# DLRM tower with bilinear embedding interactions and a three-layer perceptron

A Trainium2 kernel in raw Bass, and a series of changes to it. Each change is traced through the code, then its result is given.

Ten positions of four fields take the first ten slots of `xt`. Four positions come from 36 rounds of one-hot matmuls on the Tensor engine, which the Scalar engine rebuilds and counts in `x_out`; six come from indirect gathers that the Vector engine transposes and counts in `turned`. For each of 49 units the Tensor engine multiplies a position by its pair matrices into one of three `y_ps` slots per half, the Vector engine multiplies by the partner rows (`prod_done`), and selector matmuls add the products into `z_ps`. Finished blocks go to `z_t`, the first layer is interleaved with later units through `t_ps`, the Pool engine adds its partial results, and two small layers follow. Counting semaphores order all engines, while the sync queue loads weights and builds the mixed rows of the diagonal units by DMA.

## The inputs

The reference program's inputs, by name, type and shape:

~~~text
dense_ctx: float32 [512, 16]
ids: int32 [512, 40]
tbl_0: float32 [12500, 32]
tbl_1: float32 [1000, 32]
tbl_2: float32 [12500, 32]
tbl_3: float32 [1000, 32]
tbl_4: float32 [12500, 32]
tbl_5: float32 [1000, 32]
tbl_6: float32 [1250, 32]
tbl_7: float32 [12500, 32]
tbl_8: float32 [1250, 32]
tbl_9: float32 [1000, 32]
tbl_10: float32 [1250, 32]
tbl_11: float32 [125000, 32]
tbl_12: float32 [12500, 32]
tbl_13: float32 [1250, 32]
tbl_14: float32 [125000, 32]
tbl_15: float32 [12500, 32]
tbl_16: float32 [12500, 32]
tbl_17: float32 [1000, 32]
tbl_18: float32 [1250, 32]
tbl_19: float32 [1000, 32]
tbl_20: float32 [12500, 32]
tbl_21: float32 [1000, 32]
tbl_22: float32 [12500, 32]
tbl_23: float32 [1000, 32]
tbl_24: float32 [1000, 32]
tbl_25: float32 [1250, 32]
tbl_26: float32 [12500, 32]
tbl_27: float32 [1250, 32]
tbl_28: float32 [1250, 32]
tbl_29: float32 [1000, 32]
tbl_30: float32 [125000, 32]
tbl_31: float32 [125000, 32]
tbl_32: float32 [12500, 32]
tbl_33: float32 [12500, 32]
tbl_34: float32 [1250, 32]
tbl_35: float32 [125000, 32]
tbl_36: float32 [125000, 32]
tbl_37: float32 [1250, 32]
tbl_38: float32 [1000, 32]
tbl_39: float32 [1250, 32]
W_top1: float32 [796, 512]
b_top1: float32 [512]
W_top2: float32 [512, 256]
b_top2: float32 [256]
W_top3: float32 [256, 1]
L0_rec_bilinear_matrices: float32 [780, 32, 32]
~~~

## The kernel

This version passes the check below.

~~~python
from contextlib import ExitStack
import numpy as np
import concourse.bass as bass
from concourse import mybir
F32 = mybir.dt.float32
I32 = mybir.dt.int32
I16 = mybir.dt.int16
U16 = mybir.dt.uint16
U8 = mybir.dt.uint8
BF16 = mybir.dt.bfloat16
ALU = mybir.AluOpType
ACT = mybir.ActivationFunctionType
P = 128
BATCH, FIELDS, DIM, DENSE = 512, 40, 32, 16
BT = BATCH // P
G = P // DIM
GROUPS = FIELDS // G
COUPLES = GROUPS // 2
SPLIT = (3, 0)
UNITS = GROUPS * GROUPS // 2 - 1
PER_BLOCK = DIM // G
BLOCKS = -(-UNITS // PER_BLOCK)
FIRST_UNITS = UNITS - (BLOCKS - 1) * PER_BLOCK
N1, N2 = 512, 256
M1, M2 = N1 // P, N2 // P
FIELD = [
    [1, 3, 5, 9], [17, 19, 21, 23], [0, 2, 4, 7], [6, 8, 10, 13], [12, 15, 16, 20],
    [18, 25, 27, 28], [22, 26, 32, 33], [11, 14, 30, 31], [35, 36, 24, 29], [38, 34, 37, 39],
]
HOT_POS = [0, 1, 3, 5]
HOT_ROWS = [8, 8, 10, 10]
HOTS = len(HOT_POS)
MAX_ROWS = max(HOT_ROWS)
ROUND = [(o, r) for o in range(HOTS) for r in range(HOT_ROWS[o])]
GATHER_POS = [t for t in range(GROUPS) if t not in HOT_POS]
GATHERS = len(GATHER_POS)
CHUNKS = BATCH // DIM
UNIT = []
for c in range(COUPLES):
    UNIT += [(t, u) for t in (2 * c, 2 * c + 1) for u in range(2 * c) if (t, u) != SPLIT]
    UNIT += [(2 * c, 2 * c), (2 * c + 1, 2 * c + 1)]
FREE_ROW = [1, 0, 1, 2, 3]
STARS = [
    [None, "a0 a2 a3 b0", "a0 a3 b0 b1", "a0 b0 b1 b2", "a0 b1 b2 b3", "a0 a1 b2 b3", "a0 a1 a2 b3", "a0 a1 a2 a3"],
    ["a1 a2 a3 b0", None, "a1 a3 b0 b1", "a1 b0 b1 b2", "a1 b1 b2 b3", "a0 a1 b2 b3", "a0 a1 a2 b3", "a0 a1 a2 a3"],
    ["a1 a2 a3 b0", "a2 a3 b0 b1", None, "a2 b0 b1 b2", "a2 b1 b2 b3", "a0 a2 b2 b3", "a0 a1 a2 b3", "a0 a1 a2 a3"],
    ["a3 b0 b1 b2", "a0 a3 b0 b1", "a0 a1 a3 b0", None, "a3 b1 b2 b3", "a2 a3 b2 b3", "a1 a2 a3 b3", "a0 a1 a2 a3"],
]
MIX_RING = 2
def leaves(g, s):
    star = STARS[FREE_ROW[g // 2]][G * (g % 2) + s]
    return star and [(g - g % 2 + "ab".index(v[0]), int(v[1])) for v in star.split()]
def mix_row(g, s):
    free = FREE_ROW[g // 2]
    return s - (s > free) if g % 2 == 0 else s
def mix_slot(g, s):
    return GROUPS + 3 * (g % (2 * MIX_RING)) + mix_row(g, s)
def partner(t, u, s):
    if t != u:
        return t
    if t % 2 == 0 and s == FREE_ROW[t // 2]:
        return SPLIT[0] if t > 0 else t
    if t % 2 == 1 and s == G - 1:
        return t ^ 1
    return mix_slot(t, s)
def moving(t, u, s):
    return SPLIT[1] if t == u and 0 < t and t % 2 == 0 and s == FREE_ROW[t // 2] else u
def place(t, u, s):
    return s ^ int(partner(t, u, s & ~1) > partner(t, u, s | 1))
def mix_pieces(g):
    pieces = []
    for s in range(G):
        if leaves(g, s) is None or (g % 2 == 1 and s == G - 1):
            continue
        for jj, (source, q) in enumerate(leaves(g, s)):
            if jj > 0 and pieces[-1][2] == source and pieces[-1][3] + pieces[-1][4] == q:
                pieces[-1][4] += 1
            else:
                pieces.append([mix_slot(g, s), jj, source, q, 1])
    return pieces
HEAD_AFTER = 2
W1_EARLY = 5
Y_SLOTS = 3
PROD_UNITS = 4
LAG = 2
WARM = 14
HOT_RING = 6
UPPER_LEAD = 2
BY_SCALAR = {14: 0, 33: 1}
ONES_RING = 2
EARLY_UNIT = {31: 0, 35: 1}
PIECE_RING = 2
HOT_BANK = [(0, 1), (2, 3), (4, 5), (6, 7)]
MAT_CHUNKS = [2, 2, 4, 4, 6, 6, 8, 8, 9]
MAT0 = [sum(MAT_CHUNKS[:c]) for c in range(len(MAT_CHUNKS) + 1)]
SEL_COLS = DIM - G
LATE_BLOCK = BLOCKS - 2
LATE_PARTS = (2, 3)
L1_HALF = BATCH // 2
L1_STEP = [(b, m) for b in range(BLOCKS - 1) for m in range(M1) if b < LATE_BLOCK or m not in LATE_PARTS]
LATE_SLOT = [(2 * UNITS - 3 + n) % Y_SLOTS for n in range(Y_SLOTS)]
LATE_BANK = [2 * LATE_SLOT[1], 2 * LATE_SLOT[1] + 1, 2 * LATE_SLOT[0], 2 * LATE_SLOT[0] + 1]
LATE_READ = [2 * UNITS - 1, 2 * UNITS - 1, 2 * UNITS - 2, 2 * UNITS - 2]
L2_BANK = [2 * LATE_SLOT[2], 2 * LATE_SLOT[2] + 1]
QUARTERS = 4
AFTER = {
    "l1": list(range(5, UNITS)),
    "turn": [2, 7, 17, 23, 31, 39],
}
def place_of(k):
    if k < FIRST_UNITS:
        return 0, k
    b, r = divmod(k - FIRST_UNITS, PER_BLOCK)
    return b + 1, r
def last_unit(b):
    return FIRST_UNITS + b * PER_BLOCK - 1
def schedule():
    steps = []
    for k in range(UNITS + LAG):
        if k < UNITS:
            steps.append(("unit", k))
        if k >= LAG:
            steps.append(("sum", k - LAG))
            b, r = place_of(k - LAG)
            if k - LAG == last_unit(b):
                steps.append(("z", b))
        steps += [("l1", n) for n, after in enumerate(AFTER["l1"]) if after == k]
    return steps
def picked(o):
    return sum(HOT_ROWS[:o + 1])
def first_round(o):
    return sum(HOT_ROWS[:o])
def bass_dlrm_tower(nc, ids, rows, hot_ids, numbers, negatives, hot_tables, dense, mats, w1, b1, w2, b2, w3, select, out):
    steps = schedule()
    def x_there(engine, t):
        if t in HOT_POS:
            engine.wait_ge(x_out, 2 * HOT_POS.index(t) + 2)
        else:
            engine.wait_ge(turned, GATHER_POS.index(t) + 1)
    vector_rounds = [j for j in range(len(ROUND)) if j not in BY_SCALAR]
    scalar_rounds = [j for j in range(len(ROUND)) if j in BY_SCALAR]
    with ExitStack() as ctx:
        def sb(name, shape, dt=F32):
            return ctx.enter_context(nc.sbuf_tensor(name, shape, dt))
        def ps(name, shape, dt=F32):
            return ctx.enter_context(nc.psum_tensor(name, shape, dt))
        def sem(name):
            return ctx.enter_context(nc.semaphore(name))
        ids_sb = sb("ids_sb", [P, 2, GATHERS * CHUNKS], I32)
        row = sb("row", [P, GATHERS * CHUNKS], I32)
        x_rows = sb("x_rows", [P, GATHERS, CHUNKS, DIM])
        xt = sb("xt", [P, GROUPS + 3 * 2 * MIX_RING, BATCH])
        m_sb = sb("m_sb", [P, UNITS, P])
        prod = sb("prod", [P, PROD_UNITS, G, BATCH])
        z_t = sb("z_t", [P, BLOCKS, BATCH])
        y = sb("y", [P, P])
        w2_sb = sb("w2_sb", [P, M1, N2])
        w3_sb = sb("w3_sb", [P, M2, DIM])
        b1_sb = sb("b1_sb", [P, M1])
        b2_sb = sb("b2_sb", [P, M2])
        sel = sb("sel", [P, SEL_COLS + DIM])
        hot_id = sb("hot_id", [P, HOTS, G * BATCH], I16)
        number = sb("number", [P, HOTS, MAX_ROWS])
        negative = sb("negative", [P, len(BY_SCALAR) + 1])
        hot = sb("hot", [P, HOT_RING, G, BATCH], BF16)
        table = sb("table", [P, HOTS, G, MAX_ROWS * DIM])
        plane = sb("plane", [P, PIECE_RING, 2, G, MAX_ROWS * DIM], BF16)
        layer_cols = hot_id[:].rearrange("p o c -> p (o c)").bitcast(F32)
        h1 = layer_cols[:, 0:M1 * BATCH].rearrange("p (m b) -> p m b", m=M1)
        h2 = layer_cols[:, M1 * BATCH:(M1 + M2) * BATCH].rearrange("p (c b) -> p c b", c=M2)
        weight_cols = table[:].rearrange("p o f c -> p (o f c)")
        w1_sb = weight_cols[:, 0:BLOCKS * N1].rearrange("p (b n) -> p b n", b=BLOCKS)
        hot_cols = hot[:].rearrange("p n f c -> p (n f c)").bitcast(F32)
        plane_cols = plane[:].rearrange("p n s f c -> p (n s f c)").bitcast(F32)
        row_cols = x_rows[:].rearrange("p g c d -> p (g c d)")
        part_sb = [None, hot_cols[:, 0:M1 * BATCH], hot_cols[:, M1 * BATCH:2 * M1 * BATCH], plane_cols[:, 0:M1 * BATCH],
                   row_cols[:, 0:M1 * BATCH], row_cols[:, M1 * BATCH:(M1 + 2) * BATCH]]
        part_free = [None, None, None, None, 4, 6]
        def ones(j):
            if j in BY_SCALAR:
                n = 2 * (scalar_rounds.index(j) % ONES_RING)
                return z_t[:, 1 + n:3 + n, :].rearrange("p b c -> p (b c)").bitcast(BF16).rearrange(
                    "p (f c) -> p f c", f=G)
            return hot[:, vector_rounds.index(j) % HOT_RING, :, :]
        def upper(words):
            return words.bitcast(BF16).rearrange("p f (c two) -> p f c two", two=2)[:, :, :, 1]
        def low_byte(words, n):
            return words.bitcast(U8).rearrange("p f (c four) -> p f c four", four=4)[:, :, :, n]
        def halves(words, dt):
            return words.bitcast(dt).rearrange("p (b two) -> p b two", two=2)
        y_ps = ps("y_ps", [P, 2 * Y_SLOTS, BATCH])
        z_ps = ps("z_ps", [P, BATCH])
        t_ps = ps("t_ps", [P, BATCH])
        def hot_bank(o, which):
            n = HOT_BANK[o][which]
            return y_ps[:, n, :] if n < 2 * Y_SLOTS else (z_ps[:] if n == 2 * Y_SLOTS else t_ps[:])
        ids_in = sem("ids_in")
        cleared = sem("cleared")
        ones_half = sem("ones_half")
        ones_done = sem("ones_done")
        row_done = sem("row_done")
        number_in = sem("number_in")
        negative_in = sem("negative_in")
        hot_id_in = [sem(f"hot_id_in{o}") for o in range(HOTS)]
        table_in = [sem(f"table_in{o}") for o in range(HOTS)]
        sel_in = sem("sel_in")
        w1_in = sem("w1_in")
        w1_rest_in = sem("w1_rest_in")
        head_in = sem("head_in")
        gathered = [sem(f"gathered{g}") for g in range(GATHERS)]
        mats_in = [sem(f"mats_in{c}") for c in range(len(MAT_CHUNKS))]
        plane_done = [sem(f"plane_done{o}") for o in range(HOTS)]
        hot_done = sem("hot_done")
        hot_used = sem("hot_used")
        turned = sem("turned")
        mixed = [sem(f"mixed{g}") for g in range(GROUPS)]
        part_done = sem("part_done")
        joined = sem("joined")
        x_out = sem("x_out")
        t_out = sem("t_out")
        y_done = sem("y_done")
        prod_done = sem("prod_done")
        sum_done = sem("sum_done")
        z_out = sem("z_out")
        dense_there = sem("dense_there")
        z_last = sem("z_last")
        l1_done = sem("l1_done")
        l1_added = sem("l1_added")
        l1_out = sem("l1_out")
        l2_done = sem("l2_done")
        l2_out = sem("l2_out")
        l3_done = sem("l3_done")
        y_out = sem("y_out")
        stored = sem("stored")
        block = ctx.enter_context(nc.Block())
        @block.gpsimd
        def _(pool):
            pool.wait_ge(ids_in, 16)
            nc.gpsimd.tensor_tensor(row[:], ids_sb[:, 0, :], ids_sb[:, 1, :], ALU.add).then_inc(row_done, 1)
            pool.wait_ge(row_done, 1)
            for g in range(GATHERS):
                for c in range(CHUNKS):
                    n = g * CHUNKS + c
                    pool.indirect_dma_start(out=x_rows[:, g, c, :], out_offset=None, in_=rows,
                                            in_offset=bass.IndirectOffsetOnAxis(ap=row[:, n:n + 1], axis=0)
                                            ).then_inc(gathered[g], 16)
            for n, (b, m) in enumerate(L1_STEP):
                if b > 0:
                    pool.wait_ge(t_out, n + 1)
                    if b > 1:
                        pool.wait_ge(joined, L1_STEP.index((b - 1, m)) - M1 + 1)
                    nc.gpsimd.tensor_tensor(h1[:, m, :], part_sb[b][:, m * BATCH:(m + 1) * BATCH], h1[:, m, :],
                                            ALU.add).then_inc(joined, 1)
        @block.sync
        def _(sp):
            def load_mats(c):
                sp.dma_start(m_sb[:, MAT0[c]:MAT0[c + 1], :], mats[:, MAT0[c]:MAT0[c + 1], :]).then_inc(mats_in[c], 16)
            def load_hot_ids(o):
                sp.dma_start(hot_id[:, o, :], hot_ids[:, o, :]).then_inc(hot_id_in[o], 16)
            def load_tables(o):
                cols = slice(0, HOT_ROWS[o] * DIM)
                sp.dma_start(table[:, o, :, cols], hot_tables[:, o, :, cols]).then_inc(table_in[o], 16)
            sp.dma_start(ids_sb[:], ids).then_inc(ids_in, 16)
            load_hot_ids(0)
            load_tables(0)
            load_hot_ids(1)
            load_tables(1)
            load_hot_ids(2)
            load_tables(2)
            load_hot_ids(3)
            load_tables(3)
            for c in range(len(MAT_CHUNKS)):
                load_mats(c)
            sp.dma_start(b1_sb[:], b1).then_inc(head_in, 16)
            sp.dma_start(b2_sb[:], b2).then_inc(head_in, 16)
            sp.dma_start(w3_sb[:], w3).then_inc(head_in, 16)
            for g in range(GROUPS):
                if g == HEAD_AFTER:
                    sp.dma_start(w1_sb[:, 0:W1_EARLY, :], w1[:, 0:W1_EARLY, :]).then_inc(w1_in, 16)
                    sp.wait_ge(hot_used, len(ROUND))
                    sp.dma_start(w1_sb[:, W1_EARLY:, :], w1[:, W1_EARLY:, :]).then_inc(w1_rest_in, 16)
                    sp.dma_start(w2_sb[:], w2).then_inc(head_in, 16)
                if g >= 2 * MIX_RING:
                    sp.wait_ge(prod_done, 2 * UNIT.index((g - 2 * MIX_RING, g - 2 * MIX_RING)) + 2)
                x_there(sp, g)
                x_there(sp, g ^ 1)
                for slot, jj, source, q, n in mix_pieces(g):
                    sp.dma_start(xt[jj * DIM:(jj + n) * DIM, slot, :],
                                 xt[q * DIM:(q + n) * DIM, source, :]).then_inc(mixed[g], 16)
            sp.wait_ge(y_out, 1)
            sp.dma_start(out.rearrange("(q b) o -> q (b o)", q=QUARTERS), y[0:P:DIM, :]).then_inc(stored, 16)
            sp.wait_ge(stored, 16)
        @block.scalar
        def _(act):
            act.dma_start(number[:], numbers).then_inc(number_in, 16)
            act.dma_start(negative[:], negatives).then_inc(negative_in, 16)
            act.dma_start(sel[:], select).then_inc(sel_in, 16)
            def make_planes(o):
                pieces = 2 if o == 0 else 1
                n = HOT_ROWS[o] * DIM // pieces
                act.wait_ge(table_in[o], 16)
                if o >= PIECE_RING:
                    act.wait_ge(hot_used, picked(o - PIECE_RING))
                for piece in range(pieces):
                    cols = slice(piece * n, (piece + 1) * n)
                    for byte in (1, 0):
                        nc.scalar.activation(plane[:, o % PIECE_RING, byte, :, cols], low_byte(table[:, o, :, :], byte)[:, :, cols],
                                             ACT.Copy, scale=256.0 if byte else 1.0).then_inc(plane_done[o], 1)
            def make_ones(j):
                o, r = ROUND[j]
                n = scalar_rounds.index(j)
                act.wait_ge(hot_id_in[o], 16)
                act.wait_ge(negative_in, 16)
                columns = ones(j).rearrange("p f b -> p (f b)")
                nc.scalar.activation(columns, hot_id[:, o, :], ACT.Abs, bias=negative[:, n:n + 1]).then_inc(ones_half, 1)
                act.wait_ge(ones_half, n + 1)
                nc.scalar.activation(columns, columns, ACT.Relu, bias=negative[:, len(BY_SCALAR):],
                                     scale=-1.0).then_inc(ones_done, 1)
            def rebuild(o):
                words = xt[:, HOT_POS[o], :]
                act.wait_ge(hot_used, picked(o))
                nc.scalar.activation(halves(words, BF16)[:, :, 1], hot_bank(o, 0), ACT.Copy).then_inc(x_out, 1)
                nc.scalar.activation(halves(words, U16)[:, :, 0], hot_bank(o, 1), ACT.Copy).then_inc(x_out, 1)
            make_planes(0)
            make_planes(1)
            make_ones(scalar_rounds[0])
            rebuild(0)
            make_planes(2)
            rebuild(1)
            make_planes(3)
            make_ones(scalar_rounds[1])
            rebuild(2)
            rebuild(3)
            for what, k in steps:
                if what == "l1" and k % 2 == 1:
                    b, m = L1_STEP[k // 2]
                    act.wait_ge(part_done, k // 2 + 1)
                    if b == 0:
                        if m == 0:
                            act.wait_ge(head_in, 16 * 4)
                        nc.scalar.activation(h1[:, m, :], t_ps[:], ACT.Identity, bias=b1_sb[:, m:m + 1]).then_inc(t_out, 1)
                    else:
                        if m == 0 and part_free[b]:
                            act.wait_ge(turned, part_free[b])
                        nc.scalar.activation(part_sb[b][:, m * BATCH:(m + 1) * BATCH], t_ps[:], ACT.Copy).then_inc(t_out, 1)
                if what == "z" and k < BLOCKS - 1:
                    act.wait_ge(sum_done, last_unit(k) + 1)
                    nc.scalar.activation(z_t[:, k, :], z_ps[:], ACT.Copy).then_inc(z_out, 1)
                    if k == 0:
                        act.wait_ge(z_out, 1)
                        for q in range(G):
                            act.dma_start(z_t[(q + 1) * DIM - G:(q + 1) * DIM, 0, :],
                                          dense[q * G:(q + 1) * G, :]).then_inc(dense_there, 16)
            for m in range(M1):
                act.wait_ge(l1_added, m + 1)
                nc.scalar.activation(h1[:, m, :], h1[:, m, :], ACT.Relu).then_inc(l1_out, 1)
            for c in range(M2):
                act.wait_ge(l2_done, c + 1)
                nc.scalar.activation(h2[:, c, :], y_ps[:, L2_BANK[c], :], ACT.Relu,
                                     bias=b2_sb[:, c:c + 1]).then_inc(l2_out, 1)
            act.wait_ge(l3_done, 1)
            nc.scalar.activation(y[:], t_ps[:, 0:P], ACT.Copy).then_inc(y_out, 1)
        @block.vector
        def _(dve):
            nc.vector.memset(prod[:, 0, 0, :], 0.0).then_inc(cleared, 1)
            dve.wait_ge(number_in, 16)
            for k in range(len(ROUND)):
                o, r = ROUND[k]
                if r == 0:
                    dve.wait_ge(hot_id_in[o], 16)
                if k not in BY_SCALAR:
                    n = vector_rounds.index(k)
                    if n >= HOT_RING:
                        dve.wait_ge(hot_used, vector_rounds[n - HOT_RING] + 1)
                    nc.vector.tensor_scalar(ones(k).rearrange("p f b -> p (f b)"), hot_id[:, o, :],
                                            number[:, o, r:r + 1], None, ALU.is_equal).then_inc(hot_done, 1)
            for k in range(UNITS):
                for g in [g for g, before in enumerate(AFTER["turn"]) if before == k]:
                    t = GATHER_POS[g]
                    dve.wait_ge(gathered[g], 16 * CHUNKS)
                    nc.vector.transpose(xt[:, t, :], x_rows[:, g, :, :].rearrange("p c d -> p (c d)")).then_inc(turned, 1)
                t, u = UNIT[k]
                if u != t and all(v == w or v != t for v, w in UNIT[:k]):
                    x_there(dve, t)
                if u == t:
                    dve.wait_ge(mixed[t], 16 * len(mix_pieces(t)))
                    x_there(dve, t ^ 1)
                    pairs = [sorted(partner(t, u, s) for s in (2 * half, 2 * half + 1)) for half in range(2)]
                    partners = [xt[:, low:high + 1:high - low, :] for low, high in pairs]
                else:
                    partners = [xt[:, t, :].unsqueeze(1).to_broadcast([P, 2, BATCH])] * 2
                for half in range(2):
                    slot = (2 * k + half) % Y_SLOTS
                    dve.wait_ge(y_done, 2 * k + half + 1)
                    if half == 0 and k >= PROD_UNITS:
                        dve.wait_ge(sum_done, k - PROD_UNITS + 1)
                    nc.vector.tensor_tensor(prod[:, k % PROD_UNITS, 2 * half:2 * half + 2, :],
                                            y_ps[:, 2 * slot:2 * slot + 2, :], partners[half],
                                            ALU.mult).then_inc(prod_done, 1)
            dve.wait_ge(sum_done, UNITS)
            nc.vector.tensor_copy(z_t[:, BLOCKS - 1, :], z_ps[:]).then_inc(z_last, 1)
            for m in range(M1):
                dve.wait_ge(joined, L1_STEP.index((LATE_BLOCK - (m in LATE_PARTS), m)) - M1 + 1)
                dve.wait_ge(l1_done, m + 1)
                nc.vector.tensor_tensor(h1[:, m, :], y_ps[:, LATE_BANK[m], :], h1[:, m, :], ALU.add).then_inc(l1_added, 1)
        @block.tensor
        def _(pe):
            chunks_seen = 0
            def by_columns(bank, weights, columns, start, stop):
                for q in range(G):
                    last = nc.tensor.matmul(bank[q * DIM:(q + 1) * DIM, :], weights[:, q * DIM:(q + 1) * DIM], columns,
                                            start=start, stop=stop, skip_group_check=True)
                return last
            def late_blocks():
                for m in LATE_PARTS:
                    pe.wait_ge(prod_done, LATE_READ[m])
                    by_columns(y_ps[:, LATE_BANK[m], :], w1_sb[:, LATE_BLOCK, m * P:(m + 1) * P], z_t[:, LATE_BLOCK, :],
                               True, False)
            def first_steps(k):
                nonlocal chunks_seen
                t, u = UNIT[k]
                if MAT0[chunks_seen] <= k:
                    pe.wait_ge(mats_in[chunks_seen], 16)
                    chunks_seen += 1
                if all(w != u for _, w in UNIT[:k]):
                    x_there(pe, u)
                for s in range(G):
                    half = 2 * k + s // 2
                    slot = half % Y_SLOTS
                    if s % 2 == 0 and half >= Y_SLOTS:
                        pe.wait_ge(prod_done, half - Y_SLOTS + 1)
                    elif s % 2 == 0:
                        pe.wait_ge(x_out, 2 * half + 2)
                    rows = slice(s * DIM, (s + 1) * DIM)
                    last = nc.tensor.matmul(y_ps[:, 2 * slot + place(t, u, s) % 2, :], m_sb[rows, k, :], xt[rows, moving(t, u, s), :],
                                            start=True, stop=True)
                    if s % 2 == 1:
                        last.then_inc(y_done, 1)
            pe.wait_ge(cleared, 1)
            zeros = prod[:, 0, 0, :].bitcast(BF16)
            for _ in range(WARM):
                nc.tensor.matmul(y_ps[:, 0, :], zeros[:, BATCH:BATCH + P], zeros[:, 0:BATCH], start=True, stop=True)
            def pick(j, piece, bank, first, last):
                o, r = ROUND[j]
                for f in range(G):
                    done = nc.tensor.matmul(bank[f * DIM:(f + 1) * DIM, :], piece[:, f, r * DIM:(r + 1) * DIM], ones(j)[:, f, :],
                                            start=first, stop=last, skip_group_check=True)
                return done
            for j in range(len(ROUND) + UPPER_LEAD):
                if j in EARLY_UNIT:
                    first_steps(EARLY_UNIT[j])
                if j < len(ROUND):
                    o, r = ROUND[j]
                    if j in BY_SCALAR:
                        pe.wait_ge(ones_done, scalar_rounds.index(j) + 1)
                    else:
                        pe.wait_ge(hot_done, vector_rounds.index(j) + 1)
                    if r == 0:
                        pe.wait_ge(table_in[o], 16)
                    pick(j, upper(table[:, o, :, :]), hot_bank(o, 0), r == 0, r == HOT_ROWS[o] - 1)
                if j >= UPPER_LEAD:
                    o, r = ROUND[j - UPPER_LEAD]
                    if r == 0:
                        pe.wait_ge(plane_done[o], 2)
                    if o == 0 and r == HOT_ROWS[0] // 2:
                        pe.wait_ge(plane_done[o], 4)
                    pick(j - UPPER_LEAD, plane[:, o % PIECE_RING, 1, :, :], hot_bank(o, 1), r == 0, False)
                    pick(j - UPPER_LEAD, plane[:, o % PIECE_RING, 0, :, :], hot_bank(o, 1), False,
                         r == HOT_ROWS[o] - 1).then_inc(hot_used, 1)
            for what, k in steps:
                if what == "l1":
                    n, half = divmod(k, 2)
                    b, m = L1_STEP[n]
                    if half == 0:
                        if n == 0:
                            pe.wait_ge(w1_in, 16)
                            pe.wait_ge(x_out, 2 * HOTS)
                            pe.wait_ge(dense_there, 16 * G)
                        else:
                            pe.wait_ge(t_out, n)
                        if (b, m) == (W1_EARLY, 0):
                            pe.wait_ge(w1_rest_in, 16)
                        pe.wait_ge(z_out, b + 1)
                    part = slice(half * L1_HALF, (half + 1) * L1_HALF)
                    last = by_columns(t_ps[:, part], w1_sb[:, b, m * P:(m + 1) * P], z_t[:, b, part], True, True)
                    if half == 1:
                        last.then_inc(part_done, 1)
                if what == "unit":
                    if k not in EARLY_UNIT.values():
                        first_steps(k)
                if what == "sum":
                    b, r = place_of(k)
                    first = r == 0
                    if k == 0:
                        pe.wait_ge(sel_in, 16)
                        pe.wait_ge(x_out, 2 * HOTS)
                    if r == 0 and b >= 1:
                        pe.wait_ge(z_out, b)
                    pe.wait_ge(prod_done, 2 * k + 2)
                    window = sel[:, SEL_COLS - G * r:SEL_COLS - G * r + DIM]
                    for s in range(G):
                        last = nc.tensor.matmul(z_ps[s * DIM:(s + 1) * DIM, :], window, prod[:, k % PROD_UNITS, place(*UNIT[k], s), :],
                                                start=first, stop=(k == last_unit(b)), skip_group_check=True)
                    last.then_inc(sum_done, 1)
            late_blocks()
            pe.wait_ge(z_last, 1)
            for m in range(M1):
                pe.wait_ge(prod_done, LATE_READ[m])
                by_columns(y_ps[:, LATE_BANK[m], :], w1_sb[:, BLOCKS - 1, m * P:(m + 1) * P],
                           z_t[:, BLOCKS - 1, :], m not in LATE_PARTS, True).then_inc(l1_done, 1)
            for m in range(M1):
                pe.wait_ge(l1_out, m + 1)
                for c in range(M2):
                    last = by_columns(y_ps[:, L2_BANK[c], :], w2_sb[:, m, c * P:(c + 1) * P], h1[:, m, :],
                                      m == 0, m == M1 - 1)
                    if m == M1 - 1:
                        last.then_inc(l2_done, 1)
            pe.wait_ge(t_out, len(L1_STEP))
            for c in range(M2):
                pe.wait_ge(l2_out, c + 1)
                for q in range(QUARTERS):
                    last = nc.tensor.matmul(t_ps[q * DIM:(q + 1) * DIM, 0:P], w3_sb[:, c, :], h2[:, c, q * P:(q + 1) * P],
                                            start=(c == 0), stop=(c == M2 - 1), skip_group_check=True)
            last.then_inc(l3_done, 1)
def pair_index(i, j):
    return i * FIELDS - i * (i + 1) // 2 + j - i - 1
def kernel(**inputs):
    import concourse.bacc as bacc
    from concourse.bass_utils import run_bass_kernel_spmd
    a = {k: np.asarray(v) for k, v in inputs.items()}
    pairs = a["L0_rec_bilinear_matrices"]
    w_top1 = a["W_top1"]
    mats = np.zeros((G, DIM, UNITS, G, DIM), pairs.dtype)
    w1 = np.zeros((BLOCKS, P, N1), w_top1.dtype)
    for k, (t, u) in enumerate(UNIT):
        b, r = place_of(k)
        for s in range(G):
            v, row = moving(t, u, s), partner(t, u, s)
            if t != u or v != u:
                ends = [(row, jj) for jj in range(G)]
            else:
                ends = leaves(t, s) or []
            for jj, (w, q) in enumerate(ends):
                i, j = FIELD[v][s], FIELD[w][q]
                mats[s, :, k, jj, :] = pairs[pair_index(i, j)] if i < j else pairs[pair_index(j, i)].T
                w1[b, DIM * s + G * r + jj] = w_top1[pair_index(min(i, j), max(i, j))]
    for q in range(DENSE):
        w1[0, DIM * (q // G) + DIM - G + q % G] = w_top1[FIELDS * (FIELDS - 1) // 2 + q]
    w3 = np.zeros((P, M2, DIM), a["W_top3"].dtype)
    w3[:, :, 0] = a["W_top3"].reshape(M2, P).T
    select = np.zeros((P, SEL_COLS + DIM), np.float32)
    for p in range(P):
        select[p, SEL_COLS + p // DIM] = 1.0
    ids = np.ascontiguousarray(a["ids"])
    lower = ids.view(np.int16).reshape(BATCH, FIELDS, 2)[:, :, 0]
    gather_fields = [f for t in GATHER_POS for f in FIELD[t]]
    by_chunk = ids[:, gather_fields].reshape(CHUNKS, DIM, GATHERS, G)
    sizes = [len(a[f"tbl_{f}"]) for f in gather_fields]
    starts = np.array([sum(sizes[:n]) for n in range(len(sizes))], np.int32).reshape(GATHERS, G)
    first_rows = np.broadcast_to(starts.T[:, None, :, None], (G, DIM, GATHERS, CHUNKS))
    hot_fields = [f for p in HOT_POS for f in FIELD[p]]
    numbers = np.zeros((P, HOTS, MAX_ROWS), np.float32)
    for o in range(HOTS):
        n = HOT_ROWS[o]
        numbers[:, o, :n] = np.arange(P * n).reshape(P, n)
    negatives = np.ones((P, len(BY_SCALAR) + 1), np.float32)
    for n, j in enumerate(sorted(BY_SCALAR)):
        o, r = ROUND[j]
        negatives[:, n] = -(np.arange(P) * HOT_ROWS[o] + r)
    hot_tables = np.zeros((P, HOTS, G, MAX_ROWS, DIM), np.float32)
    for o, t in enumerate(HOT_POS):
        for f in range(G):
            rows = a[f"tbl_{FIELD[t][f]}"]
            padded = np.zeros((P * HOT_ROWS[o], DIM), rows.dtype)
            padded[:len(rows)] = rows
            hot_tables[:, o, f, :HOT_ROWS[o]] = padded.reshape(P, HOT_ROWS[o], DIM)
    arrays = {
        "ids": np.stack([by_chunk.transpose(3, 1, 2, 0), first_rows]).reshape(2, P, GATHERS * CHUNKS).transpose(1, 0, 2),
        "rows": np.concatenate([a[f"tbl_{f}"] for f in gather_fields]),
        "hot_ids": np.broadcast_to(lower[:, hot_fields].T.reshape(1, HOTS, G * BATCH), (P, HOTS, G * BATCH)),
        "numbers": numbers,
        "negatives": negatives,
        "hot_tables": hot_tables.reshape(P, HOTS, G, MAX_ROWS * DIM),
        "dense": a["dense_ctx"].T,
        "mats": mats.reshape(P, UNITS, P),
        "w1": w1.transpose(1, 0, 2),
        "b1": a["b_top1"].reshape(M1, P).T,
        "w2": a["W_top2"].reshape(M1, P, N2).transpose(1, 0, 2),
        "b2": a["b_top2"].reshape(M2, P).T,
        "w3": w3,
        "select": select,
    }
    arrays = {k: np.ascontiguousarray(v) for k, v in arrays.items()}
    nc = bacc.Bacc("TRN2", target_bir_lowering=False, num_devices=1)
    dram = {k: nc.dram_tensor(k, v.shape, mybir.dt.from_np(v.dtype), kind="ExternalInput").ap() for k, v in arrays.items()}
    out = nc.dram_tensor("out", (BATCH, 1), F32, kind="ExternalOutput").ap()
    bass_dlrm_tower(nc, out=out, **dram)
    r = run_bass_kernel_spmd(nc, [arrays], core_ids=[0])
    return r.results[0]["out"]
~~~

## The check

Each version is built for the chip and then run in the instruction-level simulator with its race detector on. The run must end, and the outputs must be finite and agree with the reference within bounds. A version can fail by a data race (a PSUM bank conflict among them), a semaphore race, a deadlock, NaN or inf, wrong values, a read of memory that it has not written, or a refusal by the build. The simulator fills memory that was never written with NaN and refuses most reads of bytes that still belong to an earlier tile.

## Change 1, to the kernel above

~~~diff
--- before.py
+++ after.py
@@ -16,7 +16,7 @@
 G = P // DIM
 GROUPS = FIELDS // G
 COUPLES = GROUPS // 2
-SPLIT = (3, 0)
+SPLIT = (5, 0)
 UNITS = GROUPS * GROUPS // 2 - 1
 PER_BLOCK = DIM // G
 BLOCKS = -(-UNITS // PER_BLOCK)
@@ -79,6 +79,8 @@
                 pieces.append([mix_slot(g, s), jj, source, q, 1])
     return pieces
 HEAD_AFTER = 2
+REST_AFTER = 4
+MATS_EARLY = 4
 W1_EARLY = 5
 Y_SLOTS = 3
 PROD_UNITS = 4
@@ -88,7 +90,7 @@
 UPPER_LEAD = 2
 BY_SCALAR = {14: 0, 33: 1}
 ONES_RING = 2
-EARLY_UNIT = {31: 0, 35: 1}
+EARLY_UNIT = {31: 0, 34: 1}
 PIECE_RING = 2
 HOT_BANK = [(0, 1), (2, 3), (4, 5), (6, 7)]
 MAT_CHUNKS = [2, 2, 4, 4, 6, 6, 8, 8, 9]
@@ -105,7 +107,7 @@
 QUARTERS = 4
 AFTER = {
     "l1": list(range(5, UNITS)),
-    "turn": [2, 7, 17, 23, 31, 39],
+    "turn": [2, 8, 17, 23, 31, 39],
 }
 def place_of(k):
     if k < FIRST_UNITS:
@@ -207,6 +209,7 @@
         w1_in = sem("w1_in")
         w1_rest_in = sem("w1_rest_in")
         head_in = sem("head_in")
+        w2_in = sem("w2_in")
         gathered = [sem(f"gathered{g}") for g in range(GATHERS)]
         mats_in = [sem(f"mats_in{c}") for c in range(len(MAT_CHUNKS))]
         plane_done = [sem(f"plane_done{o}") for o in range(HOTS)]
@@ -269,7 +272,7 @@
             load_tables(2)
             load_hot_ids(3)
             load_tables(3)
-            for c in range(len(MAT_CHUNKS)):
+            for c in range(MATS_EARLY):
                 load_mats(c)
             sp.dma_start(b1_sb[:], b1).then_inc(head_in, 16)
             sp.dma_start(b2_sb[:], b2).then_inc(head_in, 16)
@@ -277,9 +280,12 @@
             for g in range(GROUPS):
                 if g == HEAD_AFTER:
                     sp.dma_start(w1_sb[:, 0:W1_EARLY, :], w1[:, 0:W1_EARLY, :]).then_inc(w1_in, 16)
+                if g == REST_AFTER:
+                    for c in range(MATS_EARLY, len(MAT_CHUNKS)):
+                        load_mats(c)
                     sp.wait_ge(hot_used, len(ROUND))
                     sp.dma_start(w1_sb[:, W1_EARLY:, :], w1[:, W1_EARLY:, :]).then_inc(w1_rest_in, 16)
-                    sp.dma_start(w2_sb[:], w2).then_inc(head_in, 16)
+                    sp.dma_start(w2_sb[:], w2).then_inc(w2_in, 16)
                 if g >= 2 * MIX_RING:
                     sp.wait_ge(prod_done, 2 * UNIT.index((g - 2 * MIX_RING, g - 2 * MIX_RING)) + 2)
                 x_there(sp, g)
@@ -337,7 +343,7 @@
                     act.wait_ge(part_done, k // 2 + 1)
                     if b == 0:
                         if m == 0:
-                            act.wait_ge(head_in, 16 * 4)
+                            act.wait_ge(head_in, 16 * 3)
                         nc.scalar.activation(h1[:, m, :], t_ps[:], ACT.Identity, bias=b1_sb[:, m:m + 1]).then_inc(t_out, 1)
                     else:
                         if m == 0 and part_free[b]:
@@ -385,6 +391,7 @@
                 if u == t:
                     dve.wait_ge(mixed[t], 16 * len(mix_pieces(t)))
                     x_there(dve, t ^ 1)
+                    x_there(dve, SPLIT[0])
                     pairs = [sorted(partner(t, u, s) for s in (2 * half, 2 * half + 1)) for half in range(2)]
                     partners = [xt[:, low:high + 1:high - low, :] for low, high in pairs]
                 else:
@@ -508,6 +515,7 @@
                 pe.wait_ge(prod_done, LATE_READ[m])
                 by_columns(y_ps[:, LATE_BANK[m], :], w1_sb[:, BLOCKS - 1, m * P:(m + 1) * P],
                            z_t[:, BLOCKS - 1, :], m not in LATE_PARTS, True).then_inc(l1_done, 1)
+            pe.wait_ge(w2_in, 16)
             for m in range(M1):
                 pe.wait_ge(l1_out, m + 1)
                 for c in range(M2):
~~~

The change moves `SPLIT` to `(5, 0)`, shifts an early unit and a transpose, delays later `mats` and `w1` loads, gives `w2_sb` its own semaphore, and makes every diagonal unit wait on `x_there(dve, SPLIT[0])`. Two things are to be checked: whether every `w2_sb` read follows `w2_in`, and whether `x_out` can reach that wait's count without the `prod_done` that `first_steps(1)` awaits at round 34.

`w2_sb` is read only in the second-layer loop of the Tensor engine. `pe.wait_ge(w2_in, 16)` stands directly before that loop, and a single load increments `w2_in`, by 16. Every read follows the whole load.

`SPLIT[0]` is 5, the last entry of `HOT_POS`, so `x_there(dve, SPLIT[0])` asks for `x_out` >= 8. It stands under `if u == t:` with no further condition, so unit 0, `(0, 0)`, meets it before its first multiply. Increments 7 and 8 come from `rebuild(3)`, behind `act.wait_ge(hot_used, picked(o))` with `picked(3)` = 36.

After round 33 the Tensor engine has given `hot_used` 32 increments. At `j` = 34 `first_steps(1)` comes before all picks of that round, and its `s` = 2 is half 3, which waits for `prod_done` >= 1. That increment is unit 0's first multiply, held at `x_out` >= 8. The Scalar engine holds `x_out` at 6 until `hot_used` is 36. The 33rd `hot_used` stands behind the held Tensor engine, so the circle is closed.

Verdict: it deadlocks.

Result: the version deadlocked.

~~~text
DeadlockException: Deadlock detected!
simulate(): machine quiescent with 47 timeline(s) still parked — deadlock:
  core 0 I-1477: parked on DeviceAcquire { device: Engine { engine: PE, component: WAIT_STAGE }, role: OTHER, parts: DeviceParts { mask: 65535, mode: 0 } }
  core 0 I-1477: parked on SemWait { wait: SyncWait { sync_type: semaphore, id: 157, ant_name: Some("prod_done"), wait_mode: sem_ge_imm, wait_value: Some(1), wait_reg: None }, receive_overhead_ns: 29 }
  core 0 I-1478: parked on DeviceAcquire { device: Engine { engine: PE, component: WAIT_STAGE }, role: OTHER, parts: DeviceParts { mask: 65535, mode: 0 } }
  core 0 I-1480: parked on DeviceAcquire { device: Engine { engine: PE, component: WAIT_STAGE }, role: OTHER, parts: DeviceParts { mask: 65535, mode: 0 } }
[cut]
~~~

## Change 2, to the kernel above

~~~diff
--- before.py
+++ after.py
@@ -79,6 +79,8 @@
                 pieces.append([mix_slot(g, s), jj, source, q, 1])
     return pieces
 HEAD_AFTER = 2
+REST_AFTER = 4
+MATS_EARLY = 4
 W1_EARLY = 5
 Y_SLOTS = 3
 PROD_UNITS = 4
@@ -88,7 +90,7 @@
 UPPER_LEAD = 2
 BY_SCALAR = {14: 0, 33: 1}
 ONES_RING = 2
-EARLY_UNIT = {31: 0, 35: 1}
+EARLY_UNIT = {31: 0, 34: 1}
 PIECE_RING = 2
 HOT_BANK = [(0, 1), (2, 3), (4, 5), (6, 7)]
 MAT_CHUNKS = [2, 2, 4, 4, 6, 6, 8, 8, 9]
@@ -105,7 +107,7 @@
 QUARTERS = 4
 AFTER = {
     "l1": list(range(5, UNITS)),
-    "turn": [2, 7, 17, 23, 31, 39],
+    "turn": [1, 8, 17, 23, 31, 39],
 }
 def place_of(k):
     if k < FIRST_UNITS:
@@ -207,6 +209,7 @@
         w1_in = sem("w1_in")
         w1_rest_in = sem("w1_rest_in")
         head_in = sem("head_in")
+        w2_in = sem("w2_in")
         gathered = [sem(f"gathered{g}") for g in range(GATHERS)]
         mats_in = [sem(f"mats_in{c}") for c in range(len(MAT_CHUNKS))]
         plane_done = [sem(f"plane_done{o}") for o in range(HOTS)]
@@ -269,7 +272,7 @@
             load_tables(2)
             load_hot_ids(3)
             load_tables(3)
-            for c in range(len(MAT_CHUNKS)):
+            for c in range(MATS_EARLY):
                 load_mats(c)
             sp.dma_start(b1_sb[:], b1).then_inc(head_in, 16)
             sp.dma_start(b2_sb[:], b2).then_inc(head_in, 16)
@@ -277,9 +280,12 @@
             for g in range(GROUPS):
                 if g == HEAD_AFTER:
                     sp.dma_start(w1_sb[:, 0:W1_EARLY, :], w1[:, 0:W1_EARLY, :]).then_inc(w1_in, 16)
+                if g == REST_AFTER:
+                    for c in range(MATS_EARLY, len(MAT_CHUNKS)):
+                        load_mats(c)
                     sp.wait_ge(hot_used, len(ROUND))
                     sp.dma_start(w1_sb[:, W1_EARLY:, :], w1[:, W1_EARLY:, :]).then_inc(w1_rest_in, 16)
-                    sp.dma_start(w2_sb[:], w2).then_inc(head_in, 16)
+                    sp.dma_start(w2_sb[:], w2).then_inc(w2_in, 16)
                 if g >= 2 * MIX_RING:
                     sp.wait_ge(prod_done, 2 * UNIT.index((g - 2 * MIX_RING, g - 2 * MIX_RING)) + 2)
                 x_there(sp, g)
@@ -337,7 +343,7 @@
                     act.wait_ge(part_done, k // 2 + 1)
                     if b == 0:
                         if m == 0:
-                            act.wait_ge(head_in, 16 * 4)
+                            act.wait_ge(head_in, 16 * 3)
                         nc.scalar.activation(h1[:, m, :], t_ps[:], ACT.Identity, bias=b1_sb[:, m:m + 1]).then_inc(t_out, 1)
                     else:
                         if m == 0 and part_free[b]:
@@ -385,6 +391,8 @@
                 if u == t:
                     dve.wait_ge(mixed[t], 16 * len(mix_pieces(t)))
                     x_there(dve, t ^ 1)
+                    if t % 2 == 0 and t > 0:
+                        x_there(dve, SPLIT[0])
                     pairs = [sorted(partner(t, u, s) for s in (2 * half, 2 * half + 1)) for half in range(2)]
                     partners = [xt[:, low:high + 1:high - low, :] for low, high in pairs]
                 else:
@@ -508,6 +516,7 @@
                 pe.wait_ge(prod_done, LATE_READ[m])
                 by_columns(y_ps[:, LATE_BANK[m], :], w1_sb[:, BLOCKS - 1, m * P:(m + 1) * P],
                            z_t[:, BLOCKS - 1, :], m not in LATE_PARTS, True).then_inc(l1_done, 1)
+            pe.wait_ge(w2_in, 16)
             for m in range(M1):
                 pe.wait_ge(l1_out, m + 1)
                 for c in range(M2):
~~~

The change keeps `SPLIT`, moves two `turn` entries and an early unit, delays later `mats` and `w1` loads, gives `w2_sb` its own semaphore, and adds a `SPLIT[0]` wait to later even diagonal units. Two things are to be checked: whether the transpose of position 4 precedes the Vector engine's first wait on its `turned` count, and whether `first_steps(1)` at round 34 can get its `x_out` and `prod_done` counts.

With `SPLIT` at `(3, 0)`, `UNIT[2:7]` holds `(2, 0)`, `(2, 1)`, `(3, 1)`, `(2, 2)`, `(3, 3)`, so `UNIT[7]` is `(4, 0)`, the first unit of position 4. There the Vector engine runs `x_there(dve, t)`, which asks for `turned` >= 2. The `turn` list transposes position 2 before unit 1 and position 4 before unit 8. The second increment therefore stands on the same queue, behind the wait that needs it.

At round 34 `first_steps(1)` needs `x_out` >= 6, which `rebuild(2)` gives after `hot_used` 26, and `prod_done` >= 1. Unit 0 supplies the latter: the new wait excludes `t` = 0, and the transpose moved to unit 1 comes after it. This place holds.

Units 0 to 6 bring `prod_done` to 14. On the Tensor engine, half 16 of unit 8 needs 14 and passes; half 17 needs 15. That count is unit 7's first multiply, and the Vector engine waits in front of it for its own later transpose. Nothing can move either engine.

Verdict: it deadlocks.

Result: the version deadlocked.

~~~text
DeadlockException: Deadlock detected!
simulate(): machine quiescent with 56 timeline(s) still parked — deadlock:
  core 0 I-1611: parked on DeviceAcquire { device: Engine { engine: PE, component: WAIT_STAGE }, role: OTHER, parts: DeviceParts { mask: 65535, mode: 0 } }
  core 0 I-1611: parked on SemWait { wait: SyncWait { sync_type: semaphore, id: 157, ant_name: Some("prod_done"), wait_mode: sem_ge_imm, wait_value: Some(15), wait_reg: None }, receive_overhead_ns: 29 }
  core 0 I-1612: parked on DeviceAcquire { device: Engine { engine: PE, component: WAIT_STAGE }, role: OTHER, parts: DeviceParts { mask: 65535, mode: 0 } }
  core 0 I-1614: parked on DeviceAcquire { device: Engine { engine: PE, component: WAIT_STAGE }, role: OTHER, parts: DeviceParts { mask: 65535, mode: 0 } }
[cut]
~~~

## Change 3, to the kernel above

~~~diff
--- before.py
+++ after.py
@@ -16,7 +16,7 @@
 G = P // DIM
 GROUPS = FIELDS // G
 COUPLES = GROUPS // 2
-SPLIT = (3, 0)
+SPLIT = (5, 0)
 UNITS = GROUPS * GROUPS // 2 - 1
 PER_BLOCK = DIM // G
 BLOCKS = -(-UNITS // PER_BLOCK)
@@ -79,6 +79,8 @@
                 pieces.append([mix_slot(g, s), jj, source, q, 1])
     return pieces
 HEAD_AFTER = 2
+REST_AFTER = 4
+MATS_EARLY = 4
 W1_EARLY = 5
 Y_SLOTS = 3
 PROD_UNITS = 4
@@ -88,7 +90,7 @@
 UPPER_LEAD = 2
 BY_SCALAR = {14: 0, 33: 1}
 ONES_RING = 2
-EARLY_UNIT = {31: 0, 35: 1}
+EARLY_UNIT = {31: 0, 34: 1}
 PIECE_RING = 2
 HOT_BANK = [(0, 1), (2, 3), (4, 5), (6, 7)]
 MAT_CHUNKS = [2, 2, 4, 4, 6, 6, 8, 8, 9]
@@ -105,7 +107,7 @@
 QUARTERS = 4
 AFTER = {
     "l1": list(range(5, UNITS)),
-    "turn": [2, 7, 17, 23, 31, 39],
+    "turn": [1, 8, 17, 23, 31, 39],
 }
 def place_of(k):
     if k < FIRST_UNITS:
@@ -207,6 +209,7 @@
         w1_in = sem("w1_in")
         w1_rest_in = sem("w1_rest_in")
         head_in = sem("head_in")
+        w2_in = sem("w2_in")
         gathered = [sem(f"gathered{g}") for g in range(GATHERS)]
         mats_in = [sem(f"mats_in{c}") for c in range(len(MAT_CHUNKS))]
         plane_done = [sem(f"plane_done{o}") for o in range(HOTS)]
@@ -269,7 +272,7 @@
             load_tables(2)
             load_hot_ids(3)
             load_tables(3)
-            for c in range(len(MAT_CHUNKS)):
+            for c in range(MATS_EARLY):
                 load_mats(c)
             sp.dma_start(b1_sb[:], b1).then_inc(head_in, 16)
             sp.dma_start(b2_sb[:], b2).then_inc(head_in, 16)
@@ -277,9 +280,12 @@
             for g in range(GROUPS):
                 if g == HEAD_AFTER:
                     sp.dma_start(w1_sb[:, 0:W1_EARLY, :], w1[:, 0:W1_EARLY, :]).then_inc(w1_in, 16)
+                if g == REST_AFTER:
+                    for c in range(MATS_EARLY, len(MAT_CHUNKS)):
+                        load_mats(c)
                     sp.wait_ge(hot_used, len(ROUND))
                     sp.dma_start(w1_sb[:, W1_EARLY:, :], w1[:, W1_EARLY:, :]).then_inc(w1_rest_in, 16)
-                    sp.dma_start(w2_sb[:], w2).then_inc(head_in, 16)
+                    sp.dma_start(w2_sb[:], w2).then_inc(w2_in, 16)
                 if g >= 2 * MIX_RING:
                     sp.wait_ge(prod_done, 2 * UNIT.index((g - 2 * MIX_RING, g - 2 * MIX_RING)) + 2)
                 x_there(sp, g)
@@ -337,7 +343,7 @@
                     act.wait_ge(part_done, k // 2 + 1)
                     if b == 0:
                         if m == 0:
-                            act.wait_ge(head_in, 16 * 4)
+                            act.wait_ge(head_in, 16 * 3)
                         nc.scalar.activation(h1[:, m, :], t_ps[:], ACT.Identity, bias=b1_sb[:, m:m + 1]).then_inc(t_out, 1)
                     else:
                         if m == 0 and part_free[b]:
@@ -385,6 +391,8 @@
                 if u == t:
                     dve.wait_ge(mixed[t], 16 * len(mix_pieces(t)))
                     x_there(dve, t ^ 1)
+                    if t % 2 == 0 and t > 0:
+                        x_there(dve, SPLIT[0])
                     pairs = [sorted(partner(t, u, s) for s in (2 * half, 2 * half + 1)) for half in range(2)]
                     partners = [xt[:, low:high + 1:high - low, :] for low, high in pairs]
                 else:
@@ -508,6 +516,7 @@
                 pe.wait_ge(prod_done, LATE_READ[m])
                 by_columns(y_ps[:, LATE_BANK[m], :], w1_sb[:, BLOCKS - 1, m * P:(m + 1) * P],
                            z_t[:, BLOCKS - 1, :], m not in LATE_PARTS, True).then_inc(l1_done, 1)
+            pe.wait_ge(w2_in, 16)
             for m in range(M1):
                 pe.wait_ge(l1_out, m + 1)
                 for c in range(M2):
~~~

The change moves `SPLIT` to `(5, 0)`, retimes two transposes and an early unit, delays later `mats` and `w1` loads, separates `w2_in` from `head_in`, and adds a `SPLIT[0]` wait to even diagonal units above 0. Two things are to be checked: whether `first_steps(1)` at round 34 can get `prod_done` before the remaining rounds, and whether the sync queue reaches the delayed `load_mats` without needing units that read them.

At `j` = 34 `first_steps(1)` covers halves 2 and 3: it waits for `x_out` >= 6, then `prod_done` >= 1. `rebuild(2)` gives the sixth `x_out` after `hot_used` 26, which is issued at `j` = 27. The Vector engine's last one-hot needs `hot_used` 29, issued at `j` = 30. Its unit 0 then needs `mixed[0]`, `x_out` >= 4 and the `y_done` of `first_steps(0)` at `j` = 31. The `SPLIT[0]` wait skips `t` = 0, so no round from 34 on is needed.

`MATS_EARLY` = 4 loads units 0 to 11, since `MAT0[4]` is 12. Before `g` = 4 the sync queue waits only for positions 0 to 3 and for nothing on `prod_done`: `x_out` >= 6 and `turned` >= 1, the transpose before unit 1. The remaining chunks are thus issued without unit 12.

Position 4 is first multiplied in unit 8, `(4, 0)`, and is transposed just before it. The first `SPLIT[0]` wait is in unit 6, whose matmuls come after all rounds. `w2_in` and the three `head_in` loads match their waits.

Verdict: it passes the check.

Result: the version passed the check.

## Change 4, to the kernel above

~~~diff
--- before.py
+++ after.py
@@ -16,7 +16,7 @@
 G = P // DIM
 GROUPS = FIELDS // G
 COUPLES = GROUPS // 2
-SPLIT = (3, 0)
+SPLIT = (5, 0)
 UNITS = GROUPS * GROUPS // 2 - 1
 PER_BLOCK = DIM // G
 BLOCKS = -(-UNITS // PER_BLOCK)
@@ -35,9 +35,10 @@
 GATHER_POS = [t for t in range(GROUPS) if t not in HOT_POS]
 GATHERS = len(GATHER_POS)
 CHUNKS = BATCH // DIM
+PICKED_FIRST = {2: (5, 4)}
 UNIT = []
 for c in range(COUPLES):
-    UNIT += [(t, u) for t in (2 * c, 2 * c + 1) for u in range(2 * c) if (t, u) != SPLIT]
+    UNIT += [(t, u) for t in PICKED_FIRST.get(c, (2 * c, 2 * c + 1)) for u in range(2 * c) if (t, u) != SPLIT]
     UNIT += [(2 * c, 2 * c), (2 * c + 1, 2 * c + 1)]
 FREE_ROW = [1, 0, 1, 2, 3]
 STARS = [
@@ -79,6 +80,8 @@
                 pieces.append([mix_slot(g, s), jj, source, q, 1])
     return pieces
 HEAD_AFTER = 2
+REST_AFTER = 4
+MATS_EARLY = 4
 W1_EARLY = 5
 Y_SLOTS = 3
 PROD_UNITS = 4
~~~

The change moves `SPLIT` to `(5, 0)`, orders the units of position 5 before those of position 4 in their couple, and defines two constants that nothing reads. Two things are to be checked: whether position 4 of `xt` is transposed before its first reader under the unchanged `turn` list, and whether unit `(2, 2)` reads `xt[:, 5, :]` only after `x_out` has covered `rebuild(3)`.

In couple 2 the list now runs `(5, 1)`, `(5, 2)`, `(5, 3)` as units 8 to 10 and `(4, 0)` to `(4, 3)` as units 11 to 14. The `turn` entry 7 transposes position 4 before unit 7. The Vector engine first multiplies by it in unit 11, after `x_there(dve, t)` with `turned` >= 2. The sync queue waits for the same count at `g` = 4, and the Tensor engine at unit 15, `(4, 4)`. The transpose stands ahead of every Vector engine wait for it.

Unit `(2, 2)` is number 6, and its row 0 has partner 5. Its own position wait, `x_there(dve, t ^ 1)`, gives only `x_out` >= 6. Its first half, however, also waits for `sum_done` >= 6 - 4 + 1 = 3. Before sum 0 the Tensor engine runs `pe.wait_ge(x_out, 2 * HOTS)`, a count of 8, which includes both increments of `rebuild(3)`. Any `sum_done` increment therefore follows the complete rebuild of position 5, and the multiply follows `sum_done`. The read is ordered through the Tensor engine.

Verdict: it passes the check.

Result: the version passed the check.

## Change 5, on top of change 3

~~~diff
--- before.py
+++ after.py
@@ -272,7 +272,7 @@
             load_tables(2)
             load_hot_ids(3)
             load_tables(3)
-            for c in range(MATS_EARLY):
+            for c in range(len(MAT_CHUNKS)):
                 load_mats(c)
             sp.dma_start(b1_sb[:], b1).then_inc(head_in, 16)
             sp.dma_start(b2_sb[:], b2).then_inc(head_in, 16)
~~~

The change makes the first `load_mats` loop cover every chunk, while the loop at `REST_AFTER` still loads chunks from `MATS_EARLY` on. Two things are to be checked: whether the two writes of each such `m_sb` chunk are ordered against each other, and whether `mats_in[c]` at 16 guarantees that no write of that chunk overlaps the matmuls reading it.

For chunks 4 to 8 the sync queue now issues `load_mats(c)` twice, once before the `for g` loop and once at `REST_AFTER`. Between the two stand waits on `x_out` and `turned`, and none on `mats_in[c]`. The `turned` wait orders the writes all the same: the transpose before unit 1 follows unit 0, which waits for all of `mixed[0]`, and those copies come after the first loads on the same queue and 16 engines. An engine's semaphore write lands only after its earlier writes, so the first write has landed before the second is issued.

Each load adds 16, so `mats_in[4]` ends at 32. The Tensor engine waits once per chunk, with `pe.wait_ge(mats_in[chunks_seen], 16)`. `MAT0[4]` is 12, so the first reader is unit 12, row group 0. The second load is issued after `turned` >= 1 and `x_out` >= 6, and no wait on the Tensor engine's path up to that matmul covers its completion.

The Trainium skill's "DMA: Bandwidth & Descriptors" says that only a DMA's full increment means that its data has landed. The first load alone brings `mats_in[4]` to 16, so this count proves nothing of the second load, and the second write of `m_sb` is unordered with unit 12's matmul: a data race.

Verdict: it fails with a data race.

Result: the version failed with a data race.

~~~text
RaceCondition: Single-core race (core 0)
READ(m_sb) without proper synchronization with prior op WRITE(m_sb) that updates mats_in4 to 32, but this READ only waited on mats_in4 >= 16. The prior op is SDMA packets on HWDGE queue of SP (qSPDynamicHW) engines 0,1,2,3,4,5,6,7,8,9,10,11,12,13,14,15 (#49 on engine 0).
Prior Instruction I-452 :  SP DMACopy out=[dt.float32@m_sb_set+1536:[[6272, 128], [1, 768]]] in=[dt.float32@mats_set+1536:[[6272, 128], [1, 768]]] queue=qSPDynamicHW mode=Copy oob_is_err=True cce_op=AluOpType.bypass single_packet=False ant_dge_precooked=True  update:S[mats_in4]+=16
[cut]
~~~

## Change 6, on top of change 3

~~~diff
--- before.py
+++ after.py
@@ -391,8 +391,6 @@
                 if u == t:
                     dve.wait_ge(mixed[t], 16 * len(mix_pieces(t)))
                     x_there(dve, t ^ 1)
-                    if t % 2 == 0 and t > 0:
-                        x_there(dve, SPLIT[0])
                     pairs = [sorted(partner(t, u, s) for s in (2 * half, 2 * half + 1)) for half in range(2)]
                     partners = [xt[:, low:high + 1:high - low, :] for low, high in pairs]
                 else:
@@ -516,7 +514,6 @@
                 pe.wait_ge(prod_done, LATE_READ[m])
                 by_columns(y_ps[:, LATE_BANK[m], :], w1_sb[:, BLOCKS - 1, m * P:(m + 1) * P],
                            z_t[:, BLOCKS - 1, :], m not in LATE_PARTS, True).then_inc(l1_done, 1)
-            pe.wait_ge(w2_in, 16)
             for m in range(M1):
                 pe.wait_ge(l1_out, m + 1)
                 for c in range(M2):
~~~

The change removes the Vector engine's `x_there(dve, SPLIT[0])` at even diagonal units and the Tensor engine's wait on `w2_in` before the second layer. Two things are to be checked: whether unit `(2, 2)` is still ordered after the `x_out` increments for position 5 through `y_done` or `sum_done`, and whether some remaining wait orders the `w2_sb` load before the matmuls that read it.

Unit `(2, 2)` is number 6, and its row 0 reads `xt[:, 5, :]`. Without the removed line its Vector engine waits before the first multiply are `mixed[2]`, `x_out` >= 6, `y_done` >= 13 and `sum_done` >= 3. Before sum 0 the Tensor engine runs `pe.wait_ge(x_out, 2 * HOTS)`, a count of 8, which takes in both increments of `rebuild(3)`. Every `sum_done` increment follows that wait, so unit 6 and the later even diagonal units read position 5 after it is rebuilt.

The `w2_sb` load is issued on the SP queue at `g` = 4, ahead of the mix copies of position 4. The load spans 128 partitions and each mix copy a multiple of 32, so all run on 16 DMA engines. By the Trainium skill's "DMA: Bandwidth & Descriptors", an engine's semaphore write lands only after every earlier write of that engine.

In unit 15, `(4, 4)`, the Vector engine waits for the full `mixed[4]`, which therefore covers the load. It later raises `z_last`, and `pe.wait_ge(z_last, 1)` precedes every matmul that reads `w2_sb`.

Verdict: it passes the check.

Result: the version passed the check.
